# A change to a kernel

A Trainium2 kernel in Tile for eight cores. Each change is traced through the code before it is run; then its result is given, and at the end why.

## The inputs

From the reference program:

~~~python
kernel_name = 'mk_metaformer_d1_conv_nchw384_r4_7182b7'
~~~

The reference program's inputs, by name, type and shape, before any split over the cores:

~~~text
x: bfloat16 [32, 96, 56, 56]
L0_conv_Wf: bfloat16 [384, 96]
L0_conv_bf: bfloat16 [384]
L0_conv_Wv: bfloat16 [384, 96]
L0_conv_bv: bfloat16 [384]
L0_conv_Wp: bfloat16 [96, 384]
L0_conv_bp: bfloat16 [96]
L0_conv_sim_alpha: bfloat16 [1]
L0_conv_sim_beta: bfloat16 [1]
L0_ffn_W1: bfloat16 [384, 96]
L0_ffn_b1: bfloat16 [384]
L0_ffn_W2: bfloat16 [96, 384]
L0_ffn_b2: bfloat16 [96]
~~~

## The kernel

This version passes the check below.

~~~python
import ml_dtypes
import numpy as np
import concourse.bass as bass
import concourse.tile as tile
from concourse import mybir
from concourse.libnrt import PhysicalAddress, get_dma_mask_from_physical, logical_to_physical_core_id
BF = mybir.dt.bfloat16
F32 = mybir.dt.float32
I32 = mybir.dt.int32
AF = mybir.ActivationFunctionType
OP = mybir.AluOpType
X = mybir.AxisListType.X
NR = 8
NT = 1568
NQ = 784
TW = 112
GROUPS = list(range(8))
MAGIC = 0x5F3759DF
def input_shard_spec():
    return {"x": (None, None, "hbm", None)}
def _bf_table():
    cols = {}
    parts = []
    at = 0
    def put(name, arr):
        nonlocal at
        full = np.zeros((128, arr.shape[1]), np.float32)
        full[: arr.shape[0]] = arr
        cols[name] = (at, at + arr.shape[1])
        at += arr.shape[1]
        parts.append(full)
    put("ident", np.eye(128))
    pool = np.zeros((TW, 7, 16))
    for i in range(7):
        for k in range(TW):
            row, col = 4 * i + k // 28, k % 28
            pool[k, i, (row // 7) * 4 + col // 7] = 1.0
    put("pool", pool.reshape(TW, -1))
    head = np.zeros((128, 3, 8))
    for j in range(3):
        for p in range(128):
            head[p, j, (128 * j + p) // 48] = 1.0
    put("head", head.reshape(128, -1))
    sel = np.zeros((96, 55))
    sel[:, 27] = 1.0
    put("sel", sel)
    put("ones", np.ones((128, 128)))
    return np.concatenate(parts, 1).astype(ml_dtypes.bfloat16), cols
def _f32_table():
    ind1 = np.zeros((128, 76), np.float32)
    ind1[:76] = 1.0 / (76 * 96)
    ind2 = np.zeros((128, 96), np.float32)
    for o in range(95):
        for k in range(95):
            if o // 19 == k // 19:
                ind2[k, o] = 1.0 / (19 * 384)
    return np.concatenate([np.eye(128, dtype=np.float32), ind1, ind2, np.ones((128, 128), np.float32)], 1)
def _sel_table():
    t = np.zeros((8, NR, 2), np.float32)
    for p in range(8):
        for r in range(NR):
            img = 4 * r + p // 2
            g = img // 6
            lo = (4 * r) // 6
            if g < 5:
                t[p, r, g - lo] = 1.0
    return t.reshape(8, NR * 2)
def kernel(tc, ins, outs):
    nc = tc.nc
    out_d = outs[0]
    bft, bcol = _bf_table()
    cb_d = nc.inline_tensor(bft)
    cf_d = nc.inline_tensor(_f32_table())
    cs_d = nc.inline_tensor(_sel_table())
    scr = nc.dram_tensor("ln_scr", [2 * NR, 28, 56], BF, kind="Internal")
    recv = nc.dram_tensor("recv_buf", [NR, 8, 96, NT], BF, kind="Internal")
    pid_sp = nc.sync.partition_id()
    from contextlib import ExitStack
    with ExitStack() as es:
        es.enter_context(nc.allow_low_precision(reason="bf16 data"))
        es.enter_context(nc.allow_non_contiguous_dma(reason="small weights"))
        const = es.enter_context(tc.sbuf_pool(name="const", bufs=1))
        work = es.enter_context(tc.sbuf_pool(name="work", bufs=2))
        small = es.enter_context(tc.sbuf_pool(name="small", bufs=3))
        keep = es.enter_context(tc.sbuf_pool(name="keep", bufs=1))
        big = es.enter_context(tc.psum_pool(name="big", bufs=2))
        trp = es.enter_context(tc.psum_pool(name="trp", bufs=2))
        smp = es.enter_context(tc.psum_pool(name="smp", bufs=2))
        def bigt():
            return big.tile([128, 1024], F32, name="ps_big")
        def trt():
            return trp.tile([128, 1024], BF, name="ps_tr")
        def smt():
            return smp.tile([128, 512], F32, name="ps_sm")
        cb = const.tile([128, bft.shape[1]], BF, name="cb")
        nc.sync.dma_start(out=cb[:], in_=cb_d[:, :])
        c = lambda n: cb[:, bcol[n][0]:bcol[n][1]]
        ident = c("ident")
        poolind = c("pool").rearrange("p (i m) -> p i m", m=16)
        headind = c("head").rearrange("p (j h) -> p j h", h=8)
        sel = c("sel")
        ones = c("ones")
        def load_x(r):
            xt = small.tile([96, NT], BF, name="xt")
            q = pid_sp // 2
            src = ins["x"][bass.ds(q + 4 * r, 1), :, :, :].rearrange("o c h w -> (o c) (h w)")
            nc.sync.dma_start(out=xt[:], in_=src)
            return xt
        xts = [None] * NR
        xts[0] = load_x(0)
        wf = const.tile([48, 8, 97], BF, name="wf")
        wv = const.tile([48, 8, 97], BF, name="wv")
        nc.sync.dma_start(out=wf[:, :, 0:96], in_=ins["L0_conv_Wf"][:, :].rearrange("(h p) c -> p h c", p=48))
        nc.scalar.dma_start(out=wf[:, :, 96], in_=ins["L0_conv_bf"][:].rearrange("(h p) -> p h", p=48))
        cf = const.tile([128, 128 + 76 + 96 + 128], F32, name="cf")
        nc.sync.dma_start(out=cf[:], in_=cf_d[:, :])
        identf, ind1, ind2, onesf = cf[:, 0:128], cf[:, 128:204], cf[:, 204:300], cf[:, 300:428]
        nc.sync.dma_start(out=wv[:, :, 0:96], in_=ins["L0_conv_Wv"][:, :].rearrange("(h p) c -> p h c", p=48))
        nc.scalar.dma_start(out=wv[:, :, 96], in_=ins["L0_conv_bv"][:].rearrange("(h p) -> p h", p=48))
        wp = const.tile([96, 384], BF, name="wp")
        nc.sync.dma_start(out=wp[:], in_=ins["L0_conv_Wp"][:, :])
        w1 = const.tile([76, 5, 96], BF, name="w1")
        nc.sync.dma_start(out=w1[:], in_=ins["L0_ffn_W1"][0:380, :].rearrange("(g p) c -> p g c", p=76))
        w2 = const.tile([96, 384], BF, name="w2")
        nc.sync.dma_start(out=w2[:], in_=ins["L0_ffn_W2"][:, :])
        W1T = const.tile([97, 384], BF, name="W1T")
        nc.scalar.dma_start(out=W1T[96:97, :], in_=ins["L0_ffn_b1"][:].unsqueeze(0))
        vec = const.tile([128, 4], BF, name="vec")
        nc.scalar.dma_start(out=vec[0:96, 0:1], in_=ins["L0_conv_bp"][:].unsqueeze(1))
        nc.scalar.dma_start(out=vec[0:96, 1:2], in_=ins["L0_ffn_b2"][:].unsqueeze(1))
        nc.scalar.dma_start(out=vec[:, 2:3], in_=ins["L0_conv_sim_alpha"][:].unsqueeze(0).to_broadcast([128, 1]))
        nc.scalar.dma_start(out=vec[:, 3:4], in_=ins["L0_conv_sim_beta"][:].unsqueeze(0).to_broadcast([128, 1]))
        selt = const.tile([128, NR * 2], F32, name="selt")
        nc.sync.dma_start(out=selt[:], in_=cs_d[bass.ds(pid_sp, 1), :].to_broadcast([128, NR * 2]))
        bp = const.tile([96, 1], F32, name="bp")
        nc.vector.tensor_copy(bp[:], vec[0:96, 0:1])
        b2 = const.tile([96, 1], F32, name="b2")
        nc.vector.tensor_copy(b2[:], vec[0:96, 1:2])
        alpha = const.tile([128, 1], F32, name="alpha")
        nc.vector.tensor_copy(alpha[:], vec[:, 2:3])
        hbeta = const.tile([128, 1], F32, name="hbeta")
        nc.vector.tensor_scalar(hbeta[:], vec[:, 3:4], 0.5, None, op0=OP.mult)
        NB = 2
        xnq = [const.tile([97, NT + 16], BF, name=f"xnq{i}") for i in range(NB)]
        xnT = [const.tile([112, 14 * 98 + 32], BF, name=f"xnT{i}") for i in range(NB)]
        sqb = [const.tile([128, 3, NT + 16], BF, name=f"sqb{i}") for i in range(NB)]
        tnb = [const.tile([97, NT], BF, name=f"tnb{i}") for i in range(NR)]
        bdb = [const.tile([97, 1032], BF, name=f"bdb{i}") for i in range(2)]
        pmb = [const.tile([128, 128], BF, name=f"pmb{i}") for i in range(2)]
        for i in range(NB):
            nc.gpsimd.memset(xnq[i][:, NT:], 0.0)
            nc.gpsimd.memset(xnq[i][96:97, :], 1.0)
            nc.gpsimd.memset(xnT[i][:, 13 * 98:], 0.0)
            nc.gpsimd.memset(xnT[i][:, :].rearrange("p (a b) -> p a b", b=2)[:, 48:686:49, 1], 0.0)
            nc.gpsimd.memset(sqb[i][:, :, NT:], 0.0)
            nc.gpsimd.memset(bdb[i][:], 0.0)
            nc.gpsimd.memset(pmb[i][:, 96:], 0.0)
        for i in range(NR):
            nc.gpsimd.memset(tnb[i][96:97, :], 1.0)
        WfT = const.tile([97, 384], BF, name="WfT")
        Qm = const.tile([97, 8, 128], BF, name="Qm")
        MT = const.tile([97, 8, 97], BF, name="MT")
        W2T = const.tile([128, 3, 96], BF, name="W2T")
        def center(w, np_, ng, name):
            s = small.tile([np_, ng], F32, name=f"cs_{name}")
            nc.vector.tensor_reduce(s[:], w, axis=X, op=OP.add)
            nc.vector.tensor_scalar(s[:], s[:], -1.0 / 96, None, op0=OP.mult)
            nc.vector.tensor_tensor(w, w, s[:].unsqueeze(2).to_broadcast([np_, ng, 96]), op=OP.add)
        center(wf[:, :, 0:96], 48, 8, "wf")
        tr = trt()
        for h in range(8):
            nc.tensor.transpose(tr[0:97, h * 48:h * 48 + 48], wf[:, h, :], ident[0:48, 0:48])
        nc.scalar.copy(WfT[:], tr[0:97, 0:384])
        ps = bigt()
        for h in range(8):
            nc.tensor.matmul(ps[0:97, h * 128:h * 128 + 97], wf[:, h, :], wf[:, h, :], start=True, stop=True)
        nc.gpsimd.memset(Qm[:], 0.0)
        nc.scalar.copy(Qm[:, :, 0:97], ps[0:97, :].rearrange("p (h c) -> p h c", h=8)[:, :, 0:97])
        def prep_v():
            center(wv[:, :, 0:96], 48, 8, "wv")
            tr = trt()
            for h in range(8):
                nc.tensor.transpose(tr[0:48, h * 96:h * 96 + 96], wp[:, h * 48:h * 48 + 48], ident[0:96, 0:96])
            wpT = const.tile([48, 8, 96], BF, name="wpT")
            nc.scalar.copy(wpT[:].rearrange("p h o -> p (h o)"), tr[0:48, 0:768])
            ps = bigt()
            for h in range(8):
                nc.tensor.matmul(ps[0:97, h * 128:h * 128 + 96], wv[:, h, :], wpT[:, h, :], start=True, stop=True)
            nc.gpsimd.memset(MT[:, :, 96:97], 0.0)
            nc.gpsimd.memset(MT[96:97, :, 96:97], 1.0)
            nc.scalar.copy(MT[:, :, 0:96], ps[0:97, :].rearrange("p (h c) -> p h c", h=8)[:, :, 0:96])
        def prep_ffn():
            rs1 = small.tile([76, 5], F32, name="rs1")
            nc.vector.tensor_reduce(rs1[:], w1[:], axis=X, op=OP.add)
            ps = smt()
            nc.tensor.matmul(ps[0:76, 0:5], ind1[0:76, :], rs1[:], start=True, stop=True)
            mn1 = small.tile([76, 5], F32, name="mn1")
            nc.vector.tensor_copy(mn1[:], ps[0:76, 0:5])
            z1 = work.tile([76, 5, 96], F32, name="z1", bufs=1)
            nc.vector.tensor_tensor(z1[:], w1[:], mn1[:].unsqueeze(2).to_broadcast([76, 5, 96]), op=OP.subtract)
            s1 = const.tile([76, 5, 96], BF, name="s1w")
            nc.scalar.activation(s1[:], z1[:], AF.Sign)
            center(s1[:], 76, 5, "w1")
            tr = trt()
            for g in range(5):
                nc.tensor.transpose(tr[0:96, g * 76:g * 76 + 76], s1[:, g, :], ident[0:76, 0:76])
            nc.scalar.copy(W1T[0:96, 0:380], tr[0:96, 0:380])
            nc.vector.memset(W1T[0:96, 380:384], 0.0)
            rs2 = small.tile([96, 1], F32, name="rs2")
            nc.vector.tensor_reduce(rs2[:], w2[:], axis=X, op=OP.add)
            ps = smt()
            nc.tensor.matmul(ps[0:96, 0:1], ind2[0:96, :], rs2[:], start=True, stop=True)
            mn2 = small.tile([96, 1], F32, name="mn2")
            nc.vector.tensor_scalar(mn2[:], ps[0:96, 0:1], -1.0, None, op0=OP.mult)
            s2 = const.tile([96, 384], BF, name="s2w")
            nc.scalar.activation(s2[:], w2[:], AF.Sign, bias=mn2[:])
            tr = trt()
            for j in range(3):
                nc.tensor.transpose(tr[:, j * 96:j * 96 + 96], s2[:, j * 128:j * 128 + 128], ident[0:96, 0:96])
            nc.scalar.copy(W2T[:].rearrange("p j o -> p (j o)"), tr[:, 0:288])
            nc.vector.memset(W2T[:, :, 95:96], 0.0)
        def rsqrt(v, shape, name, out=None):
            n = shape
            y = small.tile(n, F32, name=f"rq_y{name}")
            a = small.tile(n, F32, name=f"rq_a{name}")
            full = tuple(slice(None) for _ in n)
            vi, yi = v.bitcast(I32), y[full].bitcast(I32)
            nc.vector.tensor_scalar(yi, vi, 1, None, op0=OP.logical_shift_right)
            nc.vector.tensor_scalar(yi, yi, -1.0, float(MAGIC), op0=OP.mult, op1=OP.add)
            for it in range(2):
                nc.vector.tensor_tensor(a[full], y[full], y[full], op=OP.mult)
                nc.vector.scalar_tensor_tensor(a[full], a[full], -0.5, v, op0=OP.mult, op1=OP.mult)
                dst = y[full] if (it == 0 or out is None) else out
                nc.vector.scalar_tensor_tensor(dst, a[full], 1.5, y[full], op0=OP.add, op1=OP.mult)
            return y
        def ln_bcast(src, slot, eps, eng):
            sq = work.tile([96, NT], BF, name="lnsq")
            eng.tensor_tensor(sq[:], src, src, op=OP.mult)
            st = smt()
            for k, a in enumerate((src, sq[:])):
                for j in range(28):
                    nc.tensor.matmul(st[0:28, k * 56:k * 56 + 56], sel[0:96, 27 - j:55 - j],
                                     a[:, j * 56:j * 56 + 56], start=j == 0, stop=j == 27)
            m2 = small.tile([28, 56], F32, name="m2")
            nc.scalar.activation(m2[:], st[0:28, 0:56], AF.Square, scale=1.0 / 96)
            v = small.tile([28, 56], F32, name="var")
            nc.vector.scalar_tensor_tensor(v[:], st[0:28, 56:112], 1.0 / 96, m2[:], op0=OP.mult, op1=OP.subtract)
            nc.vector.tensor_scalar(v[:], v[:], 0.0, eps, op0=OP.max, op1=OP.add)
            rb = small.tile([28, 56], BF, name="rbf")
            rsqrt(v[:], [28, 56], "ln", out=rb[:])
            nc.sync.dma_start(out=scr[slot, :, :], in_=rb[:])
            bc = work.tile([96, NT], BF, name="lnbc")
            nc.sync.dma_start(out=bc[:], in_=scr[slot, :, :].rearrange("a b -> (a b)").unsqueeze(0).to_broadcast([96, NT]))
            return bc
        def mm784(ps, M, lhsT, rhs, **kw):
            nc.tensor.matmul(ps[0:M, 0:512], lhsT, rhs[:, 0:512], **kw)
            nc.tensor.matmul(ps[0:M, 512:784], lhsT, rhs[:, 512:784], **kw)
        def local_max(pm, np_, name):
            m = small.tile([np_, 1], F32, name=f"lm_{name}")
            nc.vector.tensor_reduce(m[:], pm, axis=X, op=OP.max)
            ps = smt()
            nc.tensor.transpose(ps[0:1, 0:np_], m[:], identf[0:np_, 0:np_])
            o = keep.tile([1, 1], F32, name=f"lmo_{name}")
            nc.vector.tensor_reduce(o[:], ps[0:1, 0:np_], axis=X, op=OP.max)
            return o
        e1 = [keep.tile([1, 8, 1], F32, name=f"e1_{r}") for r in range(NR)]
        e2 = [keep.tile([1, 8, 1], F32, name=f"e2_{r}") for r in range(NR)]
        SG1 = keep.tile([128, 5], F32, name="SG1")
        SG2 = keep.tile([128, 5], F32, name="SG2")
        tts, y2s = [None] * NR, [None] * NR
        def stage_a1(r):
            xt = xts[r]
            bc = ln_bcast(xt[:], 2 * r, 1e-6, nc.gpsimd)
            xq = xnq[r % NB]
            v = lambda a: a.rearrange("c (a q b) -> c q a b", q=2, b=28)
            for q in range(2):
                nc.vector.tensor_tensor(xq[0:96, q * NQ:(q + 1) * NQ].rearrange("c (a b) -> c a b", b=28),
                                        v(xt[:])[:, q], v(bc[:])[:, q], op=OP.mult)
            xT = xnT[r % NB]
            for q in range(2):
                tr = trt()
                for i in range(7):
                    k = (7 * q + i) * TW
                    nc.tensor.transpose(tr[:, i * 98:i * 98 + 97], xq[0:97, k:k + 128], ident[0:97, 0:97])
                nc.scalar.copy(xT[:, 7 * q * 98:(7 * q + 7) * 98].rearrange("p (i c) -> p i c", c=98)[:, :, 0:97],
                               tr[0:112, 0:686].rearrange("p (i c) -> p i c", c=98)[:, :, 0:97])
            sq = sqb[r % NB]
            for j in range(3):
                for s in range(2):
                    ps = bigt()
                    mm784(ps, 128, WfT[:, j * 128:(j + 1) * 128], xq[0:97, s * NQ:(s + 1) * NQ], start=True, stop=True)
                    nc.scalar.activation(sq[:, j, s * NQ:(s + 1) * NQ], ps[:, 0:784], AF.Square)
            ps = smt()
            for q in range(2):
                for i in range(7):
                    k = (7 * q + i) * 98
                    nc.tensor.matmul(ps[:, q * 16:q * 16 + 16], xT[:, k:k + 128], poolind[0:112, i, :],
                                     start=i == 0, stop=i == 6)
            xp = small.tile([97, 32], BF, name="xp")
            nc.scalar.activation(xp[:], ps[0:97, 0:32], AF.Copy, scale=1.0 / 49)
            ps = smt()
            for h in range(8):
                nc.tensor.matmul(ps[:, h * 32:h * 32 + 32], Qm[:, h, :], xp[:], start=True, stop=True)
            gs = small.tile([97, 8, 32], F32, name="gs")
            nc.scalar.copy(gs[:].rearrange("p h m -> p (h m)"), ps[0:97, 0:256])
            prod = small.tile([97, 32, 8], BF, name="prod")
            nc.vector.tensor_tensor(prod[:].rearrange("p m h -> p h m"), gs[:],
                                    xp[:].unsqueeze(1).to_broadcast([97, 8, 32]), op=OP.mult)
            ps = smt()
            for q in range(2):
                nc.tensor.matmul(ps[:, q:q + 1], prod[:, q * 16:q * 16 + 16, :].rearrange("p m h -> p (m h)"),
                                 ones[0:97, 0:1], start=True, stop=True)
            ssq = small.tile([128, 2], F32, name="ssq")
            nc.vector.tensor_scalar(ssq[:], ps[:, 0:2], 1e-24, None, op0=OP.max)
            rs = rsqrt(ssq[:], [128, 2], "g")
            D = small.tile([128, 2, 128], F32, name="D")
            for q in range(2):
                nc.vector.tensor_scalar(D[:, q, :], identf, rs[:, q:q + 1], alpha[:], op0=OP.mult, op1=OP.mult)
            ps = smt()
            nc.tensor.matmul(ps[:, 0:256], onesf, D[:].rearrange("p q k -> p (q k)"), start=True, stop=True)
            gt = small.tile([97, 32, 8], mybir.dt.float16, name="gt")
            nc.vector.tensor_tensor(gt[:], gs[:].rearrange("p h m -> p m h"),
                                    ps[0:97, 0:256].rearrange("p (m h) -> p m h", h=8), op=OP.mult)
            ps = smt()
            for i in range(14):
                for j in range(3):
                    nc.tensor.matmul(ps[:, i * 8:i * 8 + 8], sq[:, j, i * TW:i * TW + 128], headind[:, j, :],
                                     start=j == 0, stop=j == 2)
            nv = small.tile([112, 112], F32, name="nv")
            nc.vector.tensor_scalar(nv[:], ps[0:112, 0:112], 1e-24, None, op0=OP.max)
            rn = rsqrt(nv[:], [112, 112], "n")
            return xp, gt, rn
        def stage_a2(r, xp, gt, rn):
            xq, xT, xt = xnq[r % NB], xnT[r % NB], xts[r]
            tt = keep.tile([96, NT], BF, name=f"tt{r}")
            tts[r] = tt
            for q in range(2):
                L = bigt()
                for i in range(7):
                    k = (7 * q + i) * TW
                    nc.tensor.matmul(L[:, i * 128:i * 128 + 128], xq[0:97, k:k + 128],
                                     gt[:, q * 16:q * 16 + 16, :].rearrange("p m h -> p (m h)"), start=True, stop=True)
                Lv = L[0:112, 0:896].rearrange("p (i m h) -> p i m h", m=16, h=8)
                mx = small.tile([112, 7, 8], F32, name="mx")
                nc.vector.tensor_reduce(mx[:], Lv.rearrange("p i m h -> p i h m"), axis=X, op=OP.max)
                co = small.tile([112, 56], F32, name="co")
                nc.vector.tensor_tensor(co[:], mx[:].rearrange("p i h -> p (i h)"), rn[:, q * 56:q * 56 + 56], op=OP.mult)
                th = small.tile([112, 56], F32, name="th")
                nc.scalar.activation(th[:], co[:], AF.Tanh, scale=0.5, bias=hbeta[0:112, :])
                sim = small.tile([112, 7, 8], BF, name="sim")
                nc.vector.tensor_scalar(sim[:].rearrange("p i h -> p (i h)"), th[:], 0.5, 0.5, op0=OP.mult, op1=OP.add)
                mk = work.tile([112, 7, 16, 8], BF, name="mk")
                nc.vector.tensor_tensor(mk[:], Lv, mx[:].unsqueeze(2).to_broadcast([112, 7, 16, 8]), op=OP.is_equal)
                S = work.tile([112, 7, 16, 8], BF, name="S")
                nc.gpsimd.tensor_tensor(S[:], mk[:], sim[:].unsqueeze(2).to_broadcast([112, 7, 16, 8]), op=OP.mult)
                Sf = S[:].rearrange("p i m h -> p i (m h)")
                ps = smt()
                for i in range(7):
                    k = (7 * q + i) * 98
                    nc.tensor.matmul(ps[:, 0:128], xT[:, k:k + 128], Sf[:, i, :], start=i == 0, stop=i == 6)
                bd = bdb[q]
                bdv = bd[:].rearrange("p (h k) -> p h k", k=129)[:, :, 0:128].rearrange("p h (m e) -> p h m e", e=8)[:, :, :, 0]
                nc.vector.tensor_tensor(bdv, ps[0:97, 0:128].rearrange("p (m h) -> p h m", h=8),
                                        xp[:, q * 16:q * 16 + 16].unsqueeze(1).to_broadcast([97, 8, 16]), op=OP.add)
                tr = trt()
                for i in range(7):
                    nc.tensor.transpose(tr[:, i * TW:i * TW + TW], Sf[:, i, :], ident[0:112, 0:112])
                ST = work.tile([128, NQ], BF, name="ST")
                nc.scalar.copy(ST[:], tr[:, 0:NQ])
                ps = smt()
                for h in range(8):
                    nc.tensor.matmul(ps[:, 0:97], bd[:, h * 128:h * 128 + 128], MT[:, h, :], start=h == 0, stop=h == 7)
                ri = small.tile([128, 1], F32, name="ri")
                nc.vector.reciprocal(ri[:], ps[:, 96:97])
                pm = pmb[q]
                nc.scalar.activation(pm[:, 0:96], ps[:, 0:96], AF.Copy, scale=ri[:])
                ps = bigt()
                mm784(ps, 128, pm[:], ST[:], start=True, stop=True)
                v = lambda a: a.rearrange("c (a q b) -> c q a b", q=2, b=28)[:, q]
                nc.vector.scalar_tensor_tensor(v(tt[:]), ps[0:96, 0:784].rearrange("c (a b) -> c a b", b=28), bp[:],
                                               v(xt[:]), op0=OP.add, op1=OP.add)
        def stage_a3(r, cc):
            tt = tts[r]
            bc = ln_bcast(tt[:], 2 * r + 1, 1e-5, nc.gpsimd)
            tn = tnb[r]
            nc.gpsimd.tensor_tensor(tn[0:96, :], tt[:], bc[:], op=OP.mult)
            pm = small.tile([128, 6], F32, name="pm1")
            for j in range(3):
                for s in range(2):
                    ps = bigt()
                    mm784(ps, 128, W1T[:, j * 128:(j + 1) * 128], tn[:, s * NQ:(s + 1) * NQ], start=True, stop=True)
                    nc.vector.tensor_reduce(pm[:, 2 * j + s:2 * j + s + 1], ps[:, 0:784], axis=X, op=OP.max,
                                            apply_absolute_value=True)
            o = local_max(pm[:], 128, f"a{r}")
            inc = cc.remote_dma_broadcast_einops(e1[r][:], o[:], remote_sem=cc.sems[r], repeat="R p f -> S p R f")
            cc.wait_inc(cc.sems[r], inc, acquire=[e1[r][:]])
        def group_scale(g, e, SG, name):
            pieces = []
            lo, hi = 12 * g, 12 * g + 12
            for r in range(NR):
                a, b = max(lo, 8 * r), min(hi, 8 * r + 8)
                if a < b:
                    pieces.append((r, a - 8 * r, b - 8 * r))
            t = small.tile([1, 4], F32, name=f"gm_{name}")
            for k, (r, a, b) in enumerate(pieces):
                nc.vector.tensor_reduce(t[:, k:k + 1], e[r][:, a:b, 0], axis=X, op=OP.max)
            gm = small.tile([1, 4], F32, name=f"gs_{name}")
            nc.vector.tensor_reduce(gm[:, 0:1], t[:, 0:len(pieces)], axis=X, op=OP.max)
            nc.vector.tensor_scalar(gm[:, 1:2], gm[:, 0:1], 1e-5, None, op0=OP.add)
            nc.vector.tensor_scalar(gm[:, 2:3], gm[:, 0:1], 1e-30, None, op0=OP.max)
            rc = small.tile([1, 2], F32, name=f"gr_{name}")
            nc.vector.reciprocal(rc[:], gm[:, 1:3])
            nc.vector.tensor_scalar(rc[:, 1:2], rc[:, 1:2], 128.0 - 1e-5, None, op0=OP.mult)
            sc = small.tile([1, 1], F32, name=f"gc_{name}")
            nc.vector.scalar_tensor_tensor(sc[:], rc[:, 0:1], 128.0, rc[:, 1:2], op0=OP.mult, op1=OP.min)
            ps = smt()
            nc.tensor.matmul(ps[:, 0:1], onesf[0:1, :], sc[:], start=True, stop=True)
            nc.vector.tensor_copy(SG[:, g:g + 1], ps[:, 0:1])
        def round_scale(r, SG, name):
            lo, hi = (4 * r) // 6, (4 * r + 3) // 6
            if lo == hi:
                return SG[:, lo:lo + 1]
            t = small.tile([128, 1], F32, name=f"rsc_{name}")
            nc.vector.tensor_scalar(t[:], SG[:, lo:lo + 1], selt[:, 2 * r:2 * r + 1], None, op0=OP.mult)
            if hi < 5:
                nc.vector.scalar_tensor_tensor(t[:], SG[:, hi:hi + 1], selt[:, 2 * r + 1:2 * r + 2], t[:],
                                               op0=OP.mult, op1=OP.add)
            return t[:]
        def stage_b(r, cc):
            s1 = round_scale(r, SG1, "b")
            tn = tnb[r]
            hq = work.tile([128, 3, NT], BF, name="hq")
            y2 = keep.tile([96, NT], BF, name=f"y2_{r}")
            y2s[r] = y2
            pm = small.tile([96, 2], F32, name="pm2")
            for s in range(2):
                for j in range(3):
                    ps = bigt()
                    mm784(ps, 128, W1T[:, j * 128:(j + 1) * 128], tn[:, s * NQ:(s + 1) * NQ], start=True, stop=True)
                    nc.scalar.activation(hq[:, j, s * NQ:(s + 1) * NQ], ps[:, 0:784], AF.Gelu, scale=s1)
                ps = bigt()
                for j in range(3):
                    mm784(ps, 96, W2T[:, j, :], hq[:, j, s * NQ:(s + 1) * NQ], start=j == 0, stop=j == 2)
                nc.scalar.activation(y2[:, s * NQ:(s + 1) * NQ], ps[0:96, 0:784], AF.Identity, bias=b2[:])
                nc.vector.tensor_reduce(pm[:, s:s + 1], y2[:, s * NQ:(s + 1) * NQ], axis=X, op=OP.max,
                                        apply_absolute_value=True)
            o = local_max(pm[:], 96, f"b{r}")
            sem = cc.sems[NR + r]
            inc = cc.remote_dma_broadcast_einops(e2[r][:], o[:], remote_sem=sem, repeat="R p f -> S p R f")
            cc.wait_inc(sem, inc, acquire=[e2[r][:]])
        def stage_c(r, cc):
            s2 = round_scale(r, SG2, "c")
            ot = y2s[r]
            nc.vector.tensor_scalar(ot[:], y2s[r][:], s2[0:96], None, op0=OP.mult)
            nc.vector.tensor_tensor(ot[:], ot[:], tts[r][:], op=OP.add)
            sem = cc.sems[2 * NR + r]
            for arm in tc.SwitchCoreId([mybir.EngineType.Pool], n=128):
                rank = arm.logical % 8
                pa0 = None
                me = arm.pa
                root = PhysicalAddress.from_phys(logical_to_physical_core_id(arm.logical - rank), node_id=arm.node_id_4)
                if rank:
                    mask = get_dma_mask_from_physical(me.phys, root.phys)
                    cc.remote_dma(recv[r, rank, :, :], ot[:], remote_sem=sem, pid=root.pnc, routing_id=root.rid,
                                  dma_engine_mask=mask)
                else:
                    tot = 0
                    for k in range(1, 8):
                        ph = logical_to_physical_core_id(arm.logical + k)
                        tot += bin(get_dma_mask_from_physical(ph, me.phys)).count("1")
                    cc.wait_inc(sem, tot, acquire=[recv[r, :, :, :]])
            dst = out_d[4 * r, :, 0:28, :].rearrange("c h w -> c (h w)")
            nc.sync.dma_start(out=dst, in_=ot[:], cond=pid_sp == 0)
            for k in range(1, 8):
                img, half = 4 * r + k // 2, k % 2
                dst = out_d[img, :, 28 * half:28 * half + 28, :].rearrange("c h w -> c (h w)")
                nc.sync.dma_start(out=dst, in_=recv[r, k, :, :], cond=pid_sp == 0)
        with tc.collective(replica_groups=[GROUPS], sems=3 * NR,
                           shared_outs=[*[e[:] for e in e1], *[e[:] for e in e2], recv[:, :, :, :]]) as cc:
            done1 = {2: [0], 3: [1, 2], 5: [3], 6: [4, 5], 8: [6, 7]}
            gdone = {2: 0, 3: 1, 5: 2, 6: 3, 8: 4}
            cdone = {0: [], 1: [0, 1], 2: [2], 3: [3, 4], 4: [5], 5: [6, 7]}
            c2 = {3: [(0, [0]), (1, [1, 2])], 6: [(2, [3]), (3, [4, 5])], 8: [(4, [6, 7])]}
            for r in range(NR):
                if r + 1 < NR:
                    xts[r + 1] = load_x(r + 1)
                st = stage_a1(r)
                if r == 0:
                    prep_v()
                stage_a2(r, *st)
                if r == 0:
                    prep_ffn()
                stage_a3(r, cc)
                n = r + 1
                if n in gdone:
                    group_scale(gdone[n], e1, SG1, "1")
                    for b in done1[n]:
                        stage_b(b, cc)
                if n in c2:
                    for g, rounds in c2[n]:
                        group_scale(g, e2, SG2, "2")
                        for b in rounds:
                            stage_c(b, cc)
~~~

## The check

Each version is built for the chip and then run in the instruction-level simulator with its race detector on. The run must end, and the outputs must be finite and agree with the reference within bounds. A version can fail by a data race, a semaphore race, a deadlock, NaN or inf, wrong values, a read of memory that it has not written, or a refusal by the build. The simulator fills memory that was never written with NaN and refuses most reads of bytes that still belong to an earlier tile. Tile gives a tile its slot at its first write; tiles of one tag take their slots in the order in which the code first writes them, while other ready work may be reordered; a deadlock over slots is found when the kernel is built.

## Change 1, to the kernel above

~~~diff
--- before.py
+++ after.py
@@ -16,6 +16,7 @@
 TW = 112
 GROUPS = list(range(8))
 MAGIC = 0x5F3759DF
+NTN = 6
 def input_shard_spec():
     return {"x": (None, None, "hbm", None)}
 def _bf_table():
@@ -84,12 +85,11 @@
         small = es.enter_context(tc.sbuf_pool(name="small", bufs=3))
         keep = es.enter_context(tc.sbuf_pool(name="keep", bufs=1))
         big = es.enter_context(tc.psum_pool(name="big", bufs=2))
-        trp = es.enter_context(tc.psum_pool(name="trp", bufs=2))
-        smp = es.enter_context(tc.psum_pool(name="smp", bufs=2))
+        smp = es.enter_context(tc.psum_pool(name="smp", bufs=4))
         def bigt():
             return big.tile([128, 1024], F32, name="ps_big")
         def trt():
-            return trp.tile([128, 1024], BF, name="ps_tr")
+            return smp.tile([128, 512], F32, name="ps_sm")[:].bitcast(BF)
         def smt():
             return smp.tile([128, 512], F32, name="ps_sm")
         cb = const.tile([128, bft.shape[1]], BF, name="cb")
@@ -101,7 +101,7 @@
         sel = c("sel")
         ones = c("ones")
         def load_x(r):
-            xt = small.tile([96, NT], BF, name="xt")
+            xt = keep.tile([96, NT], BF, name=f"xt{r}")
             q = pid_sp // 2
             src = ins["x"][bass.ds(q + 4 * r, 1), :, :, :].rearrange("o c h w -> (o c) (h w)")
             nc.sync.dma_start(out=xt[:], in_=src)
@@ -144,7 +144,7 @@
         xnq = [const.tile([97, NT + 16], BF, name=f"xnq{i}") for i in range(NB)]
         xnT = [const.tile([112, 14 * 98 + 32], BF, name=f"xnT{i}") for i in range(NB)]
         sqb = [const.tile([128, 3, NT + 16], BF, name=f"sqb{i}") for i in range(NB)]
-        tnb = [const.tile([97, NT], BF, name=f"tnb{i}") for i in range(NR)]
+        tnb = [const.tile([97, NT], BF, name=f"tnb{i}") for i in range(NTN)]
         bdb = [const.tile([97, 1032], BF, name=f"bdb{i}") for i in range(2)]
         pmb = [const.tile([128, 128], BF, name=f"pmb{i}") for i in range(2)]
         for i in range(NB):
@@ -155,7 +155,7 @@
             nc.gpsimd.memset(sqb[i][:, :, NT:], 0.0)
             nc.gpsimd.memset(bdb[i][:], 0.0)
             nc.gpsimd.memset(pmb[i][:, 96:], 0.0)
-        for i in range(NR):
+        for i in range(NTN):
             nc.gpsimd.memset(tnb[i][96:97, :], 1.0)
         WfT = const.tile([97, 384], BF, name="WfT")
         Qm = const.tile([97, 8, 128], BF, name="Qm")
@@ -233,8 +233,8 @@
                 dst = y[full] if (it == 0 or out is None) else out
                 nc.vector.scalar_tensor_tensor(dst, a[full], 1.5, y[full], op0=OP.add, op1=OP.mult)
             return y
-        def ln_bcast(src, slot, eps, eng):
-            sq = work.tile([96, NT], BF, name="lnsq")
+        def ln_bcast(src, slot, eps, eng, nm):
+            sq = work.tile([96, NT], BF, name="lnsq" + nm)
             eng.tensor_tensor(sq[:], src, src, op=OP.mult)
             st = smt()
             for k, a in enumerate((src, sq[:])):
@@ -249,7 +249,7 @@
             rb = small.tile([28, 56], BF, name="rbf")
             rsqrt(v[:], [28, 56], "ln", out=rb[:])
             nc.sync.dma_start(out=scr[slot, :, :], in_=rb[:])
-            bc = work.tile([96, NT], BF, name="lnbc")
+            bc = work.tile([96, NT], BF, name="lnbc" + nm)
             nc.sync.dma_start(out=bc[:], in_=scr[slot, :, :].rearrange("a b -> (a b)").unsqueeze(0).to_broadcast([96, NT]))
             return bc
         def mm784(ps, M, lhsT, rhs, **kw):
@@ -268,14 +268,19 @@
         SG1 = keep.tile([128, 5], F32, name="SG1")
         SG2 = keep.tile([128, 5], F32, name="SG2")
         tts, y2s = [None] * NR, [None] * NR
+        bc1, bc2, a1out = [None] * NR, [None] * NR, [None] * NR
+        def stage_a0(r):
+            bc1[r] = ln_bcast(xts[r][:], 2 * r, 1e-6, nc.gpsimd, "a")
+            yield
         def stage_a1(r):
             xt = xts[r]
-            bc = ln_bcast(xt[:], 2 * r, 1e-6, nc.gpsimd)
+            bc = bc1[r]
             xq = xnq[r % NB]
             v = lambda a: a.rearrange("c (a q b) -> c q a b", q=2, b=28)
             for q in range(2):
                 nc.vector.tensor_tensor(xq[0:96, q * NQ:(q + 1) * NQ].rearrange("c (a b) -> c a b", b=28),
                                         v(xt[:])[:, q], v(bc[:])[:, q], op=OP.mult)
+            yield
             xT = xnT[r % NB]
             for q in range(2):
                 tr = trt()
@@ -284,12 +289,16 @@
                     nc.tensor.transpose(tr[:, i * 98:i * 98 + 97], xq[0:97, k:k + 128], ident[0:97, 0:97])
                 nc.scalar.copy(xT[:, 7 * q * 98:(7 * q + 7) * 98].rearrange("p (i c) -> p i c", c=98)[:, :, 0:97],
                                tr[0:112, 0:686].rearrange("p (i c) -> p i c", c=98)[:, :, 0:97])
+                yield
             sq = sqb[r % NB]
-            for j in range(3):
-                for s in range(2):
-                    ps = bigt()
-                    mm784(ps, 128, WfT[:, j * 128:(j + 1) * 128], xq[0:97, s * NQ:(s + 1) * NQ], start=True, stop=True)
-                    nc.scalar.activation(sq[:, j, s * NQ:(s + 1) * NQ], ps[:, 0:784], AF.Square)
+            def squares():
+                for j in range(3):
+                    for s in range(2):
+                        ps = bigt()
+                        mm784(ps, 128, WfT[:, j * 128:(j + 1) * 128], xq[0:97, s * NQ:(s + 1) * NQ], start=True, stop=True)
+                        nc.scalar.activation(sq[:, j, s * NQ:(s + 1) * NQ], ps[:, 0:784], AF.Square)
+                        yield
+            sqg = squares()
             ps = smt()
             for q in range(2):
                 for i in range(7):
@@ -298,11 +307,15 @@
                                      start=i == 0, stop=i == 6)
             xp = small.tile([97, 32], BF, name="xp")
             nc.scalar.activation(xp[:], ps[0:97, 0:32], AF.Copy, scale=1.0 / 49)
+            next(sqg)
+            yield
             ps = smt()
             for h in range(8):
                 nc.tensor.matmul(ps[:, h * 32:h * 32 + 32], Qm[:, h, :], xp[:], start=True, stop=True)
             gs = small.tile([97, 8, 32], F32, name="gs")
             nc.scalar.copy(gs[:].rearrange("p h m -> p (h m)"), ps[0:97, 0:256])
+            next(sqg)
+            yield
             prod = small.tile([97, 32, 8], BF, name="prod")
             nc.vector.tensor_tensor(prod[:].rearrange("p m h -> p h m"), gs[:],
                                     xp[:].unsqueeze(1).to_broadcast([97, 8, 32]), op=OP.mult)
@@ -310,9 +323,13 @@
             for q in range(2):
                 nc.tensor.matmul(ps[:, q:q + 1], prod[:, q * 16:q * 16 + 16, :].rearrange("p m h -> p (m h)"),
                                  ones[0:97, 0:1], start=True, stop=True)
+            next(sqg)
+            yield
             ssq = small.tile([128, 2], F32, name="ssq")
             nc.vector.tensor_scalar(ssq[:], ps[:, 0:2], 1e-24, None, op0=OP.max)
             rs = rsqrt(ssq[:], [128, 2], "g")
+            next(sqg)
+            yield
             D = small.tile([128, 2, 128], F32, name="D")
             for q in range(2):
                 nc.vector.tensor_scalar(D[:, q, :], identf, rs[:, q:q + 1], alpha[:], op0=OP.mult, op1=OP.mult)
@@ -321,6 +338,8 @@
             gt = small.tile([97, 32, 8], mybir.dt.float16, name="gt")
             nc.vector.tensor_tensor(gt[:], gs[:].rearrange("p h m -> p m h"),
                                     ps[0:97, 0:256].rearrange("p (m h) -> p m h", h=8), op=OP.mult)
+            for _ in sqg:
+                yield
             ps = smt()
             for i in range(14):
                 for j in range(3):
@@ -329,12 +348,13 @@
             nv = small.tile([112, 112], F32, name="nv")
             nc.vector.tensor_scalar(nv[:], ps[0:112, 0:112], 1e-24, None, op0=OP.max)
             rn = rsqrt(nv[:], [112, 112], "n")
-            return xp, gt, rn
-        def stage_a2(r, xp, gt, rn):
+            a1out[r] = (xp, gt, rn)
+            yield
+        def stage_a2(r, q):
+            xp, gt, rn = a1out[r]
             xq, xT, xt = xnq[r % NB], xnT[r % NB], xts[r]
-            tt = keep.tile([96, NT], BF, name=f"tt{r}")
-            tts[r] = tt
-            for q in range(2):
+            tt = tts[r] = xt
+            if True:
                 L = bigt()
                 for i in range(7):
                     k = (7 * q + i) * TW
@@ -349,11 +369,13 @@
                 nc.scalar.activation(th[:], co[:], AF.Tanh, scale=0.5, bias=hbeta[0:112, :])
                 sim = small.tile([112, 7, 8], BF, name="sim")
                 nc.vector.tensor_scalar(sim[:].rearrange("p i h -> p (i h)"), th[:], 0.5, 0.5, op0=OP.mult, op1=OP.add)
+                yield
                 mk = work.tile([112, 7, 16, 8], BF, name="mk")
                 nc.vector.tensor_tensor(mk[:], Lv, mx[:].unsqueeze(2).to_broadcast([112, 7, 16, 8]), op=OP.is_equal)
                 S = work.tile([112, 7, 16, 8], BF, name="S")
                 nc.gpsimd.tensor_tensor(S[:], mk[:], sim[:].unsqueeze(2).to_broadcast([112, 7, 16, 8]), op=OP.mult)
                 Sf = S[:].rearrange("p i m h -> p i (m h)")
+                yield
                 ps = smt()
                 for i in range(7):
                     k = (7 * q + i) * 98
@@ -367,6 +389,7 @@
                     nc.tensor.transpose(tr[:, i * TW:i * TW + TW], Sf[:, i, :], ident[0:112, 0:112])
                 ST = work.tile([128, NQ], BF, name="ST")
                 nc.scalar.copy(ST[:], tr[:, 0:NQ])
+                yield
                 ps = smt()
                 for h in range(8):
                     nc.tensor.matmul(ps[:, 0:97], bd[:, h * 128:h * 128 + 128], MT[:, h, :], start=h == 0, stop=h == 7)
@@ -374,16 +397,22 @@
                 nc.vector.reciprocal(ri[:], ps[:, 96:97])
                 pm = pmb[q]
                 nc.scalar.activation(pm[:, 0:96], ps[:, 0:96], AF.Copy, scale=ri[:])
+                yield
                 ps = bigt()
                 mm784(ps, 128, pm[:], ST[:], start=True, stop=True)
                 v = lambda a: a.rearrange("c (a q b) -> c q a b", q=2, b=28)[:, q]
                 nc.vector.scalar_tensor_tensor(v(tt[:]), ps[0:96, 0:784].rearrange("c (a b) -> c a b", b=28), bp[:],
                                                v(xt[:]), op0=OP.add, op1=OP.add)
+                yield
+        def stage_l2(r):
+            bc2[r] = ln_bcast(tts[r][:], 2 * r + 1, 1e-5, nc.gpsimd, "b")
+            yield
         def stage_a3(r, cc):
             tt = tts[r]
-            bc = ln_bcast(tt[:], 2 * r + 1, 1e-5, nc.gpsimd)
-            tn = tnb[r]
+            bc = bc2[r]
+            tn = tnb[r % NTN]
             nc.gpsimd.tensor_tensor(tn[0:96, :], tt[:], bc[:], op=OP.mult)
+            yield
             pm = small.tile([128, 6], F32, name="pm1")
             for j in range(3):
                 for s in range(2):
@@ -391,9 +420,11 @@
                     mm784(ps, 128, W1T[:, j * 128:(j + 1) * 128], tn[:, s * NQ:(s + 1) * NQ], start=True, stop=True)
                     nc.vector.tensor_reduce(pm[:, 2 * j + s:2 * j + s + 1], ps[:, 0:784], axis=X, op=OP.max,
                                             apply_absolute_value=True)
+                    yield
             o = local_max(pm[:], 128, f"a{r}")
             inc = cc.remote_dma_broadcast_einops(e1[r][:], o[:], remote_sem=cc.sems[r], repeat="R p f -> S p R f")
             cc.wait_inc(cc.sems[r], inc, acquire=[e1[r][:]])
+            yield
         def group_scale(g, e, SG, name):
             pieces = []
             lo, hi = 12 * g, 12 * g + 12
@@ -428,26 +459,29 @@
             return t[:]
         def stage_b(r, cc):
             s1 = round_scale(r, SG1, "b")
-            tn = tnb[r]
-            hq = work.tile([128, 3, NT], BF, name="hq")
+            tn = tnb[r % NTN]
             y2 = keep.tile([96, NT], BF, name=f"y2_{r}")
             y2s[r] = y2
             pm = small.tile([96, 2], F32, name="pm2")
             for s in range(2):
+                hq = work.tile([128, 3, NQ], BF, name="hq")
                 for j in range(3):
                     ps = bigt()
                     mm784(ps, 128, W1T[:, j * 128:(j + 1) * 128], tn[:, s * NQ:(s + 1) * NQ], start=True, stop=True)
-                    nc.scalar.activation(hq[:, j, s * NQ:(s + 1) * NQ], ps[:, 0:784], AF.Gelu, scale=s1)
+                    nc.scalar.activation(hq[:, j, :], ps[:, 0:784], AF.Gelu, scale=s1)
+                    yield
                 ps = bigt()
                 for j in range(3):
-                    mm784(ps, 96, W2T[:, j, :], hq[:, j, s * NQ:(s + 1) * NQ], start=j == 0, stop=j == 2)
+                    mm784(ps, 96, W2T[:, j, :], hq[:, j, :], start=j == 0, stop=j == 2)
                 nc.scalar.activation(y2[:, s * NQ:(s + 1) * NQ], ps[0:96, 0:784], AF.Identity, bias=b2[:])
                 nc.vector.tensor_reduce(pm[:, s:s + 1], y2[:, s * NQ:(s + 1) * NQ], axis=X, op=OP.max,
                                         apply_absolute_value=True)
+                yield
             o = local_max(pm[:], 96, f"b{r}")
             sem = cc.sems[NR + r]
             inc = cc.remote_dma_broadcast_einops(e2[r][:], o[:], remote_sem=sem, repeat="R p f -> S p R f")
             cc.wait_inc(sem, inc, acquire=[e2[r][:]])
+            yield
         def stage_c(r, cc):
             s2 = round_scale(r, SG2, "c")
             ot = y2s[r]
@@ -477,27 +511,58 @@
                 nc.sync.dma_start(out=dst, in_=recv[r, k, :, :], cond=pid_sp == 0)
         with tc.collective(replica_groups=[GROUPS], sems=3 * NR,
                            shared_outs=[*[e[:] for e in e1], *[e[:] for e in e2], recv[:, :, :, :]]) as cc:
-            done1 = {2: [0], 3: [1, 2], 5: [3], 6: [4, 5], 8: [6, 7]}
-            gdone = {2: 0, 3: 1, 5: 2, 6: 3, 8: 4}
-            cdone = {0: [], 1: [0, 1], 2: [2], 3: [3, 4], 4: [5], 5: [6, 7]}
-            c2 = {3: [(0, [0]), (1, [1, 2])], 6: [(2, [3]), (3, [4, 5])], 8: [(4, [6, 7])]}
-            for r in range(NR):
-                if r + 1 < NR:
-                    xts[r + 1] = load_x(r + 1)
-                st = stage_a1(r)
-                if r == 0:
-                    prep_v()
-                stage_a2(r, *st)
-                if r == 0:
+            def weave(gens):
+                lists = []
+                live = [[g, 0, n] for g, n in gens]
+                while live:
+                    live.sort(key=lambda t: t[1] / t[2])
+                    t = live[0]
+                    try:
+                        next(t[0])
+                        t[1] += 1
+                    except StopIteration:
+                        live.remove(t)
+            def chain(*gs):
+                for g in gs:
+                    yield from g()
+            def later_b(g, rounds):
+                group_scale(g, e1, SG1, "1")
+                yield
+                for b in rounds:
+                    yield from stage_b(b, cc)
+            def later_c(g, rounds):
+                group_scale(g, e2, SG2, "2")
+                yield
+                for b in rounds:
+                    stage_c(b, cc)
+                    yield
+            def sched(t):
+                gens = []
+                c_at = {5: [(0, [0]), (1, [1, 2])], 8: [(2, [3]), (3, [4, 5])], 11: [(4, [6, 7])]}
+                b_at = {4: [(0, [0])], 5: [(1, [1, 2])], 7: [(2, [3])], 8: [(3, [4, 5])], 10: [(4, [6, 7])]}
+                for g, rounds in c_at.get(t, []):
+                    gens.append((later_c(g, rounds), 1 + len(rounds)))
+                for g, rounds in b_at.get(t, []):
+                    gens.append((later_b(g, rounds), 1 + 10 * len(rounds)))
+                if 0 <= t - 2 < NR:
+                    gens.append((stage_a3(t - 2, cc), 9))
+                if 0 <= t - 1 < NR:
+                    gens.append((chain(lambda: stage_a2(t - 1, 0), lambda: stage_l2(t - 1)) if False else stage_a2(t - 1, 0), 6))
+                    gens.append((stage_a2(t - 1, 1), 5.5))
+                if 0 <= t < NR:
+                    gens.append((stage_a1(t), 13))
+                if t + 1 < NR:
+                    gens.append((stage_a0(t + 1), 1.5))
+                weave(gens)
+                if 0 <= t - 1 < NR:
+                    for _ in stage_l2(t - 1):
+                        pass
+            for r in range(1, NR):
+                xts[r] = load_x(r)
+            for _ in stage_a0(0):
+                pass
+            prep_v()
+            for t in range(12):
+                sched(t)
+                if t == 0:
                     prep_ffn()
-                stage_a3(r, cc)
-                n = r + 1
-                if n in gdone:
-                    group_scale(gdone[n], e1, SG1, "1")
-                    for b in done1[n]:
-                        stage_b(b, cc)
-                if n in c2:
-                    for g, rounds in c2[n]:
-                        group_scale(g, e2, SG2, "2")
-                        for b in rounds:
-                            stage_c(b, cc)
~~~

### Trace

1. Hunks in order.
- `NTN = 6` is added.
- Pool `trp` is dropped, `smp` goes from 2 to 4 buffers, and `trt()` returns a BF bitcast of a `ps_sm` tile.
- `load_x` moves `xt` from `small` (3 buffers) to eight `keep` tiles `xt{r}`.
- `tnb` and its memset loop go from 8 to 6 tiles.
- `ln_bcast` gains `nm`, so tags `lnsq` and `lnbc` split into `a` and `b`.
- New lists `bc1`, `bc2`, `a1out`; new generator `stage_a0`.
- `stage_a1` becomes a generator, with the squares in an inner generator `sqg`.
- `stage_a2` becomes a generator per half `q`, and `tt` becomes `xt` itself.
- New `stage_l2`; `stage_a3` yields and indexes `tnb[r % NTN]`.
- `stage_b` yields, and `hq` becomes `[128, 3, NQ]` per half.
- The round loop is replaced by `weave`, `later_b`, `later_c` and `sched(t)`, with tables `c_at` and `b_at`; these touch `e1`, `e2`, `SG1`, `SG2` and semaphores 0..23.

2. PSUM space. `big` is `[128, 1024]` F32, 4096 B, so 2 banks times 2 buffers makes 4 banks. `ps_sm` is 2048 B, so 4 buffers make 4 banks. The sum is 8 banks, which is exactly the PSUM. The bitcast of 512 F32 gives 1024 BF columns; the widest use is `tr[:, 0:NQ]`, 784, and `tr[0:48, 0:768]`. The transposes write BF from BF inputs, with even run lengths or the 97-of-98 layout. For 97 elements the last slot is paired with zero, which lands in the gap column 97, as the Trainium skill's PSUM page says of odd counts. That column is not copied out. Closed.

3. SBUF space. Per partition: `xt` plus `tt` was 3 + 8 tiles of 3136 B and is now 8, saving 9408. `tnb` saves 6272. The split ln tags add 4 × 3136 = 12544. `hq` saves 9408. The total falls by 12544 B, so space closes.

4. In-place `tt = tts[r] = xt`. Does a later reader still need the old `xt`? `stage_a0(r)` and the first step of `stage_a1(r)` read it at t = r-1 and t = r; `stage_a2(r, q)` runs at t = r+1. The last instruction reads `v(xt[:])` and writes `v(tt[:])` with the same pattern on half `q`, element for element; the other half is disjoint. `stage_l2(r)` runs after `weave` of the same t. Closed.

5. `tnb[r % 6]`. `stage_a3(6)` writes slot 0 at t=8; its former reader `stage_b(0)` is at `b_at[4]`. `stage_a3(7)` writes slot 1 at t=9; `stage_b(1)` is at t=5. `stage_b(6)` and `stage_b(7)` read slots 0 and 1 at t=10. Row 96 is set in all six tiles. Closed.

6. Slot cycles. At t=2 the first round of `weave` opens `L` for `stage_a2(1, 0)` and `stage_a2(1, 1)`, taking both `big` slots across a yield. Then `stage_a3(0)` (1/9) asks for a third before the `mk` reads of `L` are written. Those `mk` instructions need only `mx`, `L` and an `mk` slot, none of which needs the third `big`; ready work may be reordered, so `L` can be released. In `smp`, the only tile held across a yield is the one read by `ssq`, among four. No cycle is seen.

7. `a1out` tiles `xp`, `gt`, `rn` and `bc1`, `bc2` each live into the next t only, with 3 or 2 buffers. `sqg` has six yields: four `next(sqg)` and two in `for _ in sqg`, so all of `sq` is written before `headind` uses it. Closed.

8. `b_at` against `e1`. Group g covers ranks-in-rounds 12g..12g+12, eight per round. Group 0 reads `e1[0]` and `e1[1]` columns 0..3; `stage_a3(1)` is at t=3 and the group at t=4. Group 1 needs round 2, a3 at t=4, read at t=5. Group 2 needs round 4, t=6, read at 7. Group 3 needs round 5, t=7, read at 8. Group 4 needs round 7, t=9, read at 10. Each is at least one whole `weave` later. `SG1` columns for `stage_b(1)` are 0 and 1, written by t=5. Closed.

9. `c_at` against `e2`. Is the same margin kept? `c_at[5]` is `(0, [0])` and `(1, [1, 2])`. `group_scale(0, e2, SG2, "2")` has pieces (0, 0, 8) and (1, 0, 4), so it reads `e2[0]` and `e2[1][:, 0:4, 0]`. `e2[1]` is filled by the broadcast at the end of `stage_b(1)`, which `b_at[5]` puts in the same t=5. `e2[2]`, needed by group 1, also comes from `b_at[5]`.

10. Which comes first inside `weave` at t=5? `gens` starts with `later_c(0, [0])` (weight 2), `later_c(1, [1, 2])` (weight 3), then `later_b(1, [1, 2])` (weight 21). All ratios are 0 and the sort is stable, so the first `next` runs `later_c` for group 0, whose first statement is `group_scale(g, e2, SG2, "2")`. The second `next` runs group 1, reading `e2[1]` columns 4..7 and `e2[2]`. Only the third `next` reaches `later_b`, and that performs just `group_scale(1, e1, ...)`. `stage_b(1)` needs nine more steps before `cc.wait_inc(sem, inc, acquire=[e2[1][:]])`. So the reads of `e2[1]` and `e2[2]` precede their broadcast and wait in the code. The replaced loop ran `stage_b` for `done1[3]` before `c2[3]`.

11. Can anything else order or fill them? No memset of `e2` exists. Dependencies follow code order, so these reduces wait for no write of `e2[1]`; no semaphore wait for round 1 (index 9) stands before them. The reduce of `e2[1]` is ready as soon as its slot in `t` is free, while the peers' sends of round 1 come only after `SG1` column 1. The bytes are still unwritten then. A peer's remote write is also unordered with this read, so a data race is possible too, but the read of unwritten bytes comes earlier in time.

12. t=8 repeats it: `c_at[8]` group 2 needs `e2[4]`, group 3 needs `e2[4]` and `e2[5]`, while `b_at[8]` produces rounds 4 and 5 in the same weave. t=11 is sound: `stage_b(6)` and `stage_b(7)` are at t=10.

13. Weighing. Space, banks, slot reuse and the `e1` schedule close. The `e2` schedule fails: `later_c` at t=5 reads `e2[1]` and `e2[2]` before any write or wait for them. The first sign expected is a read of never-written memory. The unordered remote write (race) ranks second, and NaN carried into `SG2` third.

Verdict before the run: it reads memory that it has not written, or goes out of bounds (chance of passing: 3 in 100).

### Result

The version read memory that it had not written, or went out of bounds.

~~~text
concourse.bass_interp.WorkerFailure: Worker process crashed during simulation: 2 (exit code 1), 3 (exit code 1), 4 (exit code 1), 5 (exit code 1), 6 (exit code 1), 7 (exit code 1), 8 (exit code 1)
Worker 2 raised RuntimeError: Attempt to read data for sbuf tensor e2_1_226 (id: 51) accessed memory that's uninitialized
(The other workers' errors are in this exception's `raised`, and on stderr.)
~~~

## Trying a fix

Steps 9 to 12 found this fault: worker 2's uninitialized `e2_1_226` is `e2[1]`, reduced at t=5 before `stage_b(1)` declares its broadcast. `c_at[8]` repeats the slip for `e2[4]` and `e2[5]`. Both entries must follow the weave that declares those waits: t=6 and t=9.

~~~diff
--- before.py
+++ after.py
@@ -539,5 +539,5 @@
             def sched(t):
                 gens = []
-                c_at = {5: [(0, [0]), (1, [1, 2])], 8: [(2, [3]), (3, [4, 5])], 11: [(4, [6, 7])]}
+                c_at = {6: [(0, [0]), (1, [1, 2])], 9: [(2, [3]), (3, [4, 5])], 11: [(4, [6, 7])]}
                 b_at = {4: [(0, [0])], 5: [(1, [1, 2])], 7: [(2, [3])], 8: [(3, [4, 5])], 10: [(4, [6, 7])]}
                 for g, rounds in c_at.get(t, []):
~~~

Rounds 1 and 2 finish `stage_b` at t=5, and rounds 4 and 5 at t=8, so every reduce of `e2` now follows its acquire. No tile, count or semaphore changes, and `range(12)` still reaches t=11. The `y2` and `xt` tiles are kept per round, so the later use is harmless. The risk left is a second fault that the crash hid, such as a race or a wrong value in the new weave. Chance of passing: 85 in 100.

The patched version passed the check.

The passing run confirms the cause: with the groups of `c_at` at 6 and 9 the unwritten read is gone, and the fault that the forecast feared behind it did not appear; the patched version was not run on a chip. The patch cures the fault. It gives up the weaving of those groups with the `stage_b` work of t=5 and t=8. The two moved entries were tested together, so the t=9 one is not proven alone.

## Why change 1 failed

The deciding rule is a settled tool fact: `cc.wait_inc` executes nothing here, and of the accesses of the acquired buffer only the later ones wait for the count. A reduce traced before the declaration does not wait for that count. The replaced loop protected these lines by running `stage_b` for `done1[n]` before `c2[n]`.

By the code a chip could be harmed too: nothing orders the read behind the peers' writes, so the maximum could come from stale bytes.

The trace in hindsight. Steps 9 and 10 decided it, and both hold. Recounts agree: semaphore index 9, nine yields in `stage_b`, eight of them before the wait, which comes on the ninth step, SBUF down 12544 B, 8 PSUM banks. The part of the message that is printed reports no race. The patched version settles in the simulator the doubt on in-place `xt`. The race raised in step 11 and ranked second in step 13 is absent there, since the reads come after the acquire.

To carry over. When a loop with collectives is rewoven into a schedule table, check for each group that every round it reads was announced by `cc.wait_inc` earlier in the traced order. An announcement in an earlier weave is always early enough; one in the same weave is early enough only if its step is traced before the read. In this weave a read in the first step of a generator listed ahead of its producer is traced before the announcement and does not wait for its count.
